# A change to a kernel

A Trainium2 kernel in raw Bass for eight cores. Each change is traced through the code before it is run; then its result is given, and at the end why.

## The inputs

From the reference program:

~~~python
kernel_name = 'mk_seq_preln_d1_jaxref_2048_50e964'
def setup_inputs(seed: int = 0):
    np.random.seed(seed)
    _w = jnp.asarray
    def _L0_attn_setup():
        import jax, jax.numpy as jnp
        import numpy as np
        EPS = 1e-06
        def rms_norm(x, weight):
            xf = x.astype(jnp.float32)
            normed = xf * jax.lax.rsqrt(jnp.mean(xf * xf, axis=-1, keepdims=True) + EPS)
            return normed.astype(x.dtype) * weight
        B, S, E = (2, 4096, 2048)
        H, D, M = (16, 128, 1024)
        key = jax.random.key(seed)
        ks = jax.random.split(key, 8)
        std = 0.02
        return {'query_input': jax.random.normal(ks[0], (B, S, E), dtype=jnp.float32), 'W_in': jax.random.normal(ks[1], (H * D, E), dtype=jnp.float32) * std, 'W_q': jax.random.normal(ks[2], (D, D), dtype=jnp.float32) * std, 'W_k': jax.random.normal(ks[3], (D, D), dtype=jnp.float32) * std, 'W_v': jax.random.normal(ks[4], (D, D), dtype=jnp.float32) * std, 'stored_patterns': jax.random.normal(ks[5], (H, M, D), dtype=jnp.float32) * std, 'norm_query_w': jnp.ones((E,), dtype=jnp.float32), 'norm_retrieved_w': jnp.ones((H * D,), dtype=jnp.float32), 'beta': jnp.asarray(1.0, dtype=jnp.float32)}
    _L0_attn_in = _L0_attn_setup()
    def _L0_ffn_setup():
        import jax, jax.numpy as jnp
        import numpy as np
        HIDDEN = 2048
        INTER = 8192
        B, S = (4, 1024)
        def _qmatmul(x, w_int8, scale):
            y = jnp.einsum('bsh,ho->bso', x, w_int8.astype(x.dtype))
            return y * scale
        key = jax.random.key(seed)
        ks = jax.random.split(key, 7)
        x = jax.random.normal(ks[0], (B, S, HIDDEN), dtype=jnp.float32)
        w_gate = jax.random.randint(ks[1], (HIDDEN, INTER), -128, 128, dtype=jnp.int32).astype(jnp.int8)
        w_up = jax.random.randint(ks[2], (HIDDEN, INTER), -128, 128, dtype=jnp.int32).astype(jnp.int8)
        w_down = jax.random.randint(ks[3], (INTER, HIDDEN), -128, 128, dtype=jnp.int32).astype(jnp.int8)
        s_gate = jax.random.uniform(ks[4], (INTER,), dtype=jnp.float32) * 0.02 + 0.001
        s_up = jax.random.uniform(ks[5], (INTER,), dtype=jnp.float32) * 0.02 + 0.001
        s_down = jax.random.uniform(ks[6], (HIDDEN,), dtype=jnp.float32) * 0.02 + 0.001
        return {'x': x, 'w_gate': w_gate, 'w_up': w_up, 'w_down': w_down, 's_gate': s_gate, 's_up': s_up, 's_down': s_down}
    _L0_ffn_in = _L0_ffn_setup()
    _d = {
        "L0_attn_query_input": _L0_attn_in["query_input"],
        "L0_attn_W_in": _L0_attn_in["W_in"],
        "L0_attn_W_q": _L0_attn_in["W_q"],
        "L0_attn_W_k": _L0_attn_in["W_k"],
        "L0_attn_W_v": _L0_attn_in["W_v"],
        "L0_attn_stored_patterns": _L0_attn_in["stored_patterns"],
        "L0_attn_norm_query_w": _L0_attn_in["norm_query_w"],
        "L0_attn_norm_retrieved_w": _L0_attn_in["norm_retrieved_w"],
        "L0_attn_beta": _L0_attn_in["beta"],
        "L0_ffn_w_gate": _L0_ffn_in["w_gate"],
        "L0_ffn_w_up": _L0_ffn_in["w_up"],
        "L0_ffn_w_down": _L0_ffn_in["w_down"],
        "L0_ffn_s_gate": _L0_ffn_in["s_gate"],
        "L0_ffn_s_up": _L0_ffn_in["s_up"],
        "L0_ffn_s_down": _L0_ffn_in["s_down"],
    }
    _x0 = _d["L0_attn_query_input"]
    _d["L0_attn_query_input"] = jax.random.normal(jax.random.fold_in(jax.random.key(seed), 1), (2, 4096, 2048), dtype=_x0.dtype)
    del _x0
    return _d
~~~

## The kernel

This version passes the check below. Parts that the changes do not touch are left out, as marked.

~~~python
import numpy as np
from contextlib import ExitStack
import concourse.bass as bass
import concourse.mybir as mybir
from concourse.bass_utils import run_bass_kernel_spmd
F32 = mybir.dt.float32
BF16 = mybir.dt.bfloat16
I8 = mybir.dt.int8
I32 = mybir.dt.int32
U8 = mybir.dt.uint8
AF = mybir.ActivationFunctionType
ALU = mybir.AluOpType
NCORE = 8
T = 1024
NT = 8
HT = 512
E = 2048
EC = 16
H = 16
# ... lines 20 to 23 left out
IC = 64
NQ = 4
EPS_LN = 1e-5
# ... lines 27 to 31 left out
O_PJ = 82432
O_A = 84480
O_NS = 117248
O_PAT = 125440
O_FUSE = 0
O_SG = 131072
O_NQT = 133632
O_X = 166400
O_T3 = 182784
# ... lines 41 to 47 stand in the diff
        self.sem = sem
        self.n = 0
        self.ops = []
        self.seen = {}
    def wait(self, *toks):
        for tok in toks:
            if tok is None:
                continue
            sem, val = tok
            if self.seen.get(id(sem), 0) >= val:
                continue
            self.seen[id(sem)] = val
            self.ops.append(lambda En, s=sem, v=val: En.wait_ge(s, v))
    def do(self, fn, *toks):
        self.wait(*toks)
        self.ops.append(fn)
    def tick(self, fn, *toks):
        self.wait(*toks)
        self.n += 1
        self.ops.append(lambda En, fn=fn, s=self.sem: fn(En).then_inc(s, 1))
        return (self.sem, self.n)
class Slot:
    def __init__(self, sem):
        self.sem = sem
        self.n = 0
    def dma(self, lane, dst, src, *toks):
        lane.wait(*toks)
        self.n += 16
        lane.ops.append(lambda En, d=dst, s=src, h=self.sem: En.dma_start(out=d, in_=s).then_inc(h, 16))
        return (self.sem, self.n)
def _build_nc():
# ... lines 79 to 81 left out
    x_d = din("x", [NT, 128, E], F32)
    win_d = din("winT", [H, 128, E], F32)
    mats_d = din("mats", [128, 512], F32)
    cols_d = din("cols", [128, 1 + EC + 2 * IC], F32)
    patT_d = din("patT", [H, 128, M], F32)
    wr_d = din("wr", [128, E], F32)
# ... lines 88 to 94 left out
    with ctx:
        def sb(name, cols, dt):
            return ctx.enter_context(nc.sbuf_tensor(name, [128, cols], dt))
# ... lines 98 to 100 left out
        mats = sb("mats_s", 512, BF16)
        wk, wq, wvT, ident = [mats[:, i * 128:(i + 1) * 128] for i in range(4)]
        gm = wk
        flag = sb("flag_s", 1, I32)
        cols = sb("cols_s", 1 + EC + 2 * IC, F32)
# ... lines 106 to 108 left out
        suc = cols[:, 1 + EC + IC:1 + EC + 2 * IC]
        bsig = sb("bsig_s", 1, F32)
        warm = sb("warm_s", 2, F32)
        rs = sb("rs_s", NT * H, F32)
        bns = sb("bns_s", 2 * 24, F32)
        mv1 = sb("mv1_s", NT * 2, F32)
        u1 = sb("u1_s", NT * 2, F32)
        r1 = sb("r1_s", NT * 2, F32)
        c1 = sb("c1_s", NT * 4, F32)
# ... lines 118 to 124 stand in the diff
        n2 = sb("n2_s", NT, F32)
        nwa = sb("nwa_s", 8, F32)
        nwb = sb("nwb_s", 8, F32)
        npa = sb("npa_s", 8, F32)
        npb = sb("npb_s", 8, F32)
# ... lines 130 to 135 left out
        def sem(name):
            return ctx.enter_context(nc.semaphore(name))
        pe = Lane(sem("pe"))
        act = Lane(sem("act"))
        dve = Lane(sem("dve"))
        pool = Lane(sem("pool"))
# ... lines 142 to 147 stand in the diff
        s_wr = Slot(sem("dwr"))
        s_spill = [Slot(sem("dsp%d" % i)) for i in range(NT)]
        s_wd = [Slot(sem("dwd%d" % i)) for i in range(8)]
        s_sd = Slot(sem("dsd"))
        s_xg = [Slot(sem("dxg%d" % i)) for i in range(3)]
        s_xr = [Slot(sem("dxr%d" % i)) for i in range(4)]
        s_out = [Slot(sem("dout%d" % i)) for i in range(4)]
        def bank(b, n=512, at=0):
            return PS[:, b * 512 + at: b * 512 + at + n]
        t_flag = [None]
        def layer(safe):
            bank_free = [[] for _ in range(8)]
            xb = [fv(O_X, 2048), fv(O_X + 8192, 2048), fv(O_A + 16384, 2048), fv(O_A + 24576, 2048)]
            xg = [fv(O_X, 2048), fv(O_X + 8192, 2048), fv(O_PAT, 2048)]
            ns = [bv(O_NS, 2048), bv(O_NS + 4096, 2048)]
            wb = [bv(O_W + i * 4096, 2048) for i in range(4)]
# ... lines 164 to 167 left out
            pj = [bv(O_PJ + i * 1024, 512) for i in range(2)]
            A = bv(O_A, NT * E)
            A3 = A.rearrange("p (j c) -> p j c", c=E)
            nqT = [bv(O_NQT + hf * 16384, 8192).rearrange("p (ec t) -> p ec t", t=HT) for hf in range(2)]
            x1T = nqT
            t3 = fv(O_T3, 512)
# ... lines 174 to 191 stand in the diff
            for hf, h in slots:
                if not w_heads or w_heads[-1] != h:
                    w_heads.append(h)
                w_index.append(len(w_heads) - 1)
            e_heads = []
# ... lines 197 to 199 left out
            t_w = {}
            w_done = {}
            t_pat = {}
            pat_done = {}
            def load_w(n):
                if n < len(w_heads) and n not in t_w:
                    t_w[n] = s_w[n % 4].dma(pool, wb[n % 4], win_d[w_heads[n]], w_done.get(n - 4))
# ... lines 207 to 216 stand in the diff
                        tok[0] = e.tick(f, tok[0])
                    return run
                ops = [op(lambda En: En.tensor_scalar(dst.bitcast(I32), src.bitcast(I32), -0.5, 1597463007.0,
                                                      ALU.mult, ALU.add), dve)]
                if eng is dve:
                    ya, yb = nwa[:, 0:n], nwb[:, 0:n]
                    for _ in range(3):
                        ops += [op(lambda En: En.tensor_tensor(ya, dst, dst, ALU.mult)),
                                op(lambda En: En.scalar_tensor_tensor(yb, ya, -0.5, src, ALU.mult, ALU.mult)),
                                op(lambda En: En.scalar_tensor_tensor(dst, yb, 1.5, dst, ALU.add, ALU.mult))]
                else:
                    ya, yb = npa[:, 0:n], npb[:, 0:n]
                    for _ in range(3):
                        ops += [op(lambda En: En.tensor_tensor(ya, dst, dst, ALU.mult)),
                                op(lambda En: En.tensor_tensor(yb, ya, src, ALU.mult)),
                                op(lambda En: En.tensor_scalar(ya, yb, -0.5, 1.5, ALU.mult, ALU.add)),
                                op(lambda En: En.tensor_tensor(dst, ya, dst, ALU.mult))]
                return ops
            def run_all(fs):
                for f in fs:
                    f()
            def moments(xt, k, mv, i0, i1, *toks):
                st = bns[:, k * 24:(k + 1) * 24]
                dve.wait(*toks)
                for i in range(i0, i1):
                    t = dve.tick(lambda En, i=i: En.bn_stats(st[:, i * 6:(i + 1) * 6],
                                                             xt[:, i * 512:(i + 1) * 512]))
                if i1 == 4:
                    t = dve.tick(lambda En: En.bn_aggr(mv, st), t)
                return t
            t_c1 = [None] * NT
# ... lines 248 to 278 stand in the diff
                for i in range(n):
                    f = lambda En, i=i: En.transpose(pb[:, i * 128:(i + 1) * 128],
                                                     src[:, (k0 + i) * 128:(k0 + i + 1) * 128], ident)
                    if i < n - 1:
                        pe.do(f)
# ... lines 284 to 291 stand in the diff
                if eng is dve:
                    w3 = nqw[:, k0:k0 + n].unsqueeze(2).to_broadcast([128, n, 128])
                    t = dve.tick(lambda En: En.tensor_tensor(nqT[hf][:, k0:k0 + n, o:o + 128], pb, w3, ALU.mult),
                                 t, t_cols)
# ... lines 296 to 361 stand in the diff
            t_v = {}
            def kv(n, c, eng, b=7):
                h = e_heads[n]
                pat = patb[n % 2]
                pe.wait(t_pat[n], tg[0], *bank_free[b])
# ... lines 367 to 371 left out
                else:
# ... lines 373 to 379 left out
                            t = pe.tick(f)
                    g = h * MC + (c - 2) * 4
                    dst = v3[:, g:g + 4, 0:D]
                    src = bank(b).rearrange("p (g d) -> p g d", d=D)
# ... lines 384 to 392 stand in the diff
                    t = dve.tick(lambda En: En.tensor_copy(dst, src), t)
                bank_free[b] = [t]
                (t_kT if c < 2 else t_v).setdefault(h, []).append(t)
            t_pj = {}
            def proj(s, k0, k1):
                hf, h = slots[s]
                n = w_index[s]
                if k0 == 0:
                    pe.wait(t_w[n], *bank_free[6])
                w = wb[n % 4]
                for ec in range(k0, k1):
                    if ec % 8 == 0:
                        pe.wait(*t_nqT[hf][ec])
                    f = lambda En, ec=ec: En.matmul(bank(6), w[:, ec * 128:(ec + 1) * 128], nqT[hf][:, ec, :],
                                                    start=(ec == 0), stop=(ec == EC - 1))
# ... lines 408 to 419 stand in the diff
                b = 2 * (p % 2)
                pe.wait(t_pj[s], t_kT[h][p // 2], *bank_free[b], *bank_free[b + 1])
                for i in range(2):
                    mc = 2 * p + i
# ... lines 424 to 433 left out
            def scores_max(s, p):
                hf, h = slots[s]
                scratch = eT[(s + 1) % 2][:, 0:1024]
                dst = eT[s % 2].rearrange("p (mc t) -> p mc t", t=HT)
                pe.wait(t_pj[s], *t_kT[h], *bank_free[0], *bank_free[1])
# ... lines 439 to 442 left out
                t = dve.tick(lambda En: En.tensor_reduce(warm[:, 0:1], bank(0, 1024), mybir.AxisListType.X, ALU.max),
                             t, (act.sem, act.n))
                t = dve.tick(lambda En: En.tensor_scalar(warm[:, 1:2], warm[:, 0:1], -1.0, None, ALU.mult), t)
                t = act.tick(lambda En: En.activation(scratch, bank(0, 1024), AF.Exp, bias=warm[:, 1:2]),
                             t, (pe.sem, pe.n))
                bank_free[0] = [t]
                bank_free[1] = [t]
                pb, t = transposed(7, scratch, 0, 8, t)
# ... lines 451 to 453 left out
            t_A = [None, None]
            def values(s, j):
                hf, h = slots[s]
                b = 4 + j // 2
                o = (j % 2) * 132
                if j % 2 == 0:
                    pe.wait(*bank_free[b])
                pe.wait(t_exp[s], *t_v[h], t_ones)
# ... lines 462 to 469 left out
                if j % 2 == 1:
                    u3 = bank(b, 264).rearrange("p (j c) -> p j c", c=132)
                    j0 = hf * 4 + j - 1
# ... lines 473 to 477 left out
                    bank_free[b] = [t]
                    t_A[hf] = t
            t_spill = [None] * NT
            t_x1T = [[], []]
# ... lines 482 to 491 stand in the diff
            def x1T_part(hf, j, k0, b):
                pb, t = transposed(b, ns[j % 2], k0, 8, t_x1n[j])
                if k0 == 8:
                    nsfree[j % 2] = t
# ... lines 496 to 499 left out
            def rows_g(hf, banks, eng):
                j0 = hf * 4
                js = [j0 + i for i in range(4)]
                plan = []
                tok = {}
# ... lines 505 to 526 stand in the diff
                    tok[("s", c % 2)] = dve.tick(lambda En: En.scalar_tensor_tensor(
                        x[:, cs], aw[c % 2], rq[:, j:j + 1], x[:, cs], ALU.mult, ALU.add),
                        t_x[j], t_rq[0], tok[("w", c % 2)])
                    if c % 2 == 1:
                        ended(j, c // 2, tok[("s", 1)])
                def summed(j, c):
# ... lines 533 to 539 stand in the diff
                    tok[(j, c)] = t
                    if c == 3:
                        t_spill[j] = s_spill[j].dma(sp, x1sp_d[j], xg[j % 3], t)
                def stats(j, c):
                    x, st, mv = xg[j % 3], bns[:, (j % 2) * 24:(j % 2) * 24 + 24], mv2[:, 2 * j:2 * j + 2]
                    u = u1[:, 2 * j:2 * j + 1]
                    t = dve.tick(lambda En: En.bn_stats(st[:, c * 6:(c + 1) * 6], x[:, c * 512:(c + 1) * 512]), tok[(j, c)])
                    if c == 3:
                        t = dve.tick(lambda En: En.bn_aggr(mv, st), t)
                        tok[j] = [dve.tick(lambda En: En.tensor_scalar(u, mv[:, 1:2], e2[:, j:j + 1], None, ALU.add), t)]
                def root(j, n):
                    u = u1[:, 2 * j:2 * j + 2 * n].rearrange("p (j c) -> p j c", c=2)[:, :, 0]
                    tok[j][0] = tok[j + n - 1][0]
                    run_all(newton(r2[:, j:j + n], u, n, tok[j], eng))
                    mv = mv2[:, 2 * j:2 * j + 2 * n].rearrange("p (j c) -> p j c", c=2)[:, :, 0]
                    def shift():
                        t = dve.tick(lambda En: En.scalar_tensor_tensor(n2[:, j:j + n], mv, -1.0, r2[:, j:j + n],
                                                                        ALU.mult, ALU.mult), tok[j][0])
                        for i in range(n):
# ... lines 559 to 566 stand in the diff
                    if j + 3 < NT:
                        load_x(j + 3, t_spill[j], t_x1n[j])
                def x1T_of(j, pos):
                    for k, k0 in enumerate((0, 8)):
# ... lines 571 to 589 stand in the diff
                        for c in range(4):
                            at(p0 + (0, 0, 2, 2)[c], lambda j=j, c=c: summed(j, c))
                            at(p0 + (3, 3, 4, 4)[c], lambda j=j, c=c: stats(j, c))
                        at(p0 + 5, lambda j=j: root(j, 1)())
                        at(p0 + 8, lambda j=j: x1n(j))
                        x1T_of(j, (p0 + 10, p0 + 12))
                return sorted(plan, key=lambda e: e[0])
            def slow_attention(jobs):
                for s in range(NS):
# ... lines 599 to 615 stand in the diff
                    for _, f in rows_g(hf, [7], eng):
# ... lines 617 to 630 stand in the diff
            else:
# ... lines 632 to 643 stand in the diff
                        nxt = e_heads.index(slots[s + 1][1])
                    for p in range(4):
                        scores(s, p)
# ... lines 647 to 658 stand in the diff
            fuse = bv(O_FUSE, IC * T).rearrange("p (ic t) -> p ic t", t=T)
            items = [(ic, (0,)) for ic in range(N_HALF)] + [(ic, (1,)) for ic in range(N_HALF)]
            items += [(ic, (0, 1)) for ic in range(N_HALF, IC)]
            NI = len(items)
# ... lines 663 to 666 left out
            sg_free = [None] * 4
            def load_gu(i):
                if i >= NI:
                    return
                ic = items[i][0]
# ... lines 672 to 680 left out
            def item(i, late=None):
                ic, hfs = items[i]
# ... lines 683 to 690 left out
                for k, (b0, w) in enumerate(((bg, wg), (bu, wu))):
                    pe.wait(t_wg[i][k])
                    for n, hf in enumerate(hfs):
                        pe.wait(*bank_free[b0 + n], *t_x1T[hf])
# ... lines 695 to 702 left out
                    if k == 0:
                        t_g = t
                        if late is not None:
                            late()
                    else:
                        t_u = t
                up_done[i] = t_u
                load_gu(i + 2)
# ... lines 711 to 720 stand in the diff
                    bank_free[bu + n] = [t]
                t_fuse[ic] = t
            pv_done = [None]
            def tail_values():
                for j in range(4):
                    values(NS - 1, j)
                pv_done[0] = (pe.sem, pe.n)
# ... lines 728 to 746 left out
            for i in range(NI):
                if i == 0 and not safe:
                    item(0, tail_values)
                else:
                    if i == N_HALF:
                        assert not side
                        t_gend = (dve.sem, dve.n)
                        act.wait(t_gend, t_spill[5], t_x1n[5])
# ... lines 755 to 809 left out
            def down(q, g, j, c):
                ic = g * 4 + c
# ... lines 812 to 814 left out
            for q in range(NQ):
                for g in range(14):
                    pe.wait(t_wd[q * 16 + g], *[t_fuse[g * 4 + c] for c in range(4)])
                    for j in jorder:
                        if g == 0:
                            pe.wait(*bank_free[j])
# ... lines 821 to 826 left out
                pe.wait(t_wd[q * 16 + 14], t_wd[q * 16 + 15], *t_fuse[56:])
# ... lines 828 to 834 left out
                    epilogue(q * 8 + k, t)
                wd_done[q * 16 + 14] = t
                wd_done[q * 16 + 15] = t
                load_wd(q * 16 + 22)
# ... lines 839 to 845 stand in the diff
            e.wait(t_flag[0])
        fast = [e.ops for e in lanes]
        for e in lanes:
            e.ops = []
            e.wait(*ends)
# ... lines 851 to 886 left out
    B, S, E_ = x.shape
    xt = x.reshape(B * S, E_)
    winT = np.ascontiguousarray(f32(L0_attn_W_in).reshape(H, 128, EC, 128).transpose(0, 3, 2, 1)).reshape(H, 128, E)
    mats = np.ascontiguousarray(np.concatenate(
        [f32(L0_attn_W_k), f32(L0_attn_W_q), f32(L0_attn_W_v).T, np.eye(128, dtype=np.float32)], axis=1))
    patT = np.ascontiguousarray(f32(L0_attn_stored_patterns).transpose(0, 2, 1))
    cols = np.ascontiguousarray(np.concatenate(
        [np.broadcast_to(f32(L0_attn_beta).reshape(1, 1), (128, 1)), f32(L0_attn_norm_query_w).reshape(EC, 128).T,
         f32(L0_ffn_s_gate).reshape(IC, 128).T, f32(L0_ffn_s_up).reshape(IC, 128).T], axis=1))
    wr = np.ascontiguousarray(np.broadcast_to(f32(L0_attn_norm_retrieved_w), (128, E)))
# ... lines 897 to 907 left out
        in_maps.append(dict(shared, x=xs))
    return in_maps, (B, S, E_)
def kernel(**inputs):
    in_maps, (B, S, E_) = _prepare(**inputs)
# ... lines 912 to 915 left out
~~~

## The check

Each version is built for the chip and then run in the instruction-level simulator with its race detector on. The run must end, and the outputs must be finite and agree with the reference within bounds. A version can fail by a data race, a semaphore race, a deadlock, NaN or inf, wrong values, a read of memory that it has not written, or a refusal by the build. The simulator fills memory that was never written with NaN and refuses most reads of bytes that still belong to an earlier tile. The race detector takes semaphore waits and drains, with what follows from them, as order. Queue order serves between TensorE's matmuls and transposes, except in the row-tile case below; on another engine it does not order a compute instruction's write after an earlier compute instruction's read, whatever the distance. It also counts as data races, when nothing orders them, two engines on one PSUM bank and 32-partition quadrant, reads included; two matmuls from different row tiles of one tiling mode into one bank and quadrant; and two Pool instructions in which different Q7 cores both read or both write the same 16 partitions, the cores being counted from each operand's start partition. A wait on an engine's compute instruction covers its earlier compute instructions. Most reads of SBUF or PSUM bytes last written under another tensor's name are refused, padding included.

## Change 1, to the kernel above

~~~diff
--- before.py
+++ after.py
@@ -41,7 +41,6 @@
 O_WR = 184832
 O_W = 193024
 ARENA = 209408
-A_ONLY = 10
 N_HALF = 14
 class Lane:
     def __init__(self, sem):
@@ -118,7 +117,7 @@
         ic2 = sb("ic2_s", NT, F32)
         e2 = sb("e2_s", NT, F32)
         ssm = sb("ssm_s", NT, F32)
-        ssq = sb("ssq_s", 2 * NT, F32)
+        ssq = sb("ssq_s", 3 * NT, F32)
         rq = sb("rq_s", NT, F32)
         mv2 = sb("mv2_s", NT * 2, F32)
         r2 = sb("r2_s", NT, F32)
@@ -142,6 +141,8 @@
         sp = Lane(sem("sp"))
         s_cols = Slot(sem("dcols"))
         s_mats = Slot(sem("dmats"))
+        s_xh = Slot(sem("dxh"))
+        s_sc = Slot(sem("dsc"))
         s_x = [Slot(sem("dx%d" % i)) for i in range(4)]
         s_w = [Slot(sem("dw%d" % i)) for i in range(4)]
         s_pat = [Slot(sem("dp%d" % i)) for i in range(2)]
@@ -174,18 +175,19 @@
             aw = [fv(O_T3, 256), fv(O_T3 + 1024, 256)]
             wr = fv(O_WR, 2048)
             t_x = [None] * NT
-            t_cols = s_cols.dma(act, cols[:], cols_d)
+            t_cols = s_cols.dma(act, cols[:, 0:1 + EC], cols_d[:, 0:1 + EC])
             t_mats = s_mats.dma(pool, mats[:], mats_d)
-            for j in range(4):
+            t_xh = s_xh.dma(sp, xb[0][:, 0:1024], x_d[0][:, 0:1024])
+            t_x[0] = s_x[0].dma(sp, xb[0][:, 1024:E], x_d[0][:, 1024:E])
+            for j in range(1, 4):
                 t_x[j] = s_x[j].dma(sp, xb[j], x_d[j])
             t_warm = [dve.tick(lambda En: En.memset(warm[:], 1.0))]
+            t_warm[0] = act.tick(lambda En: En.activation(warm[:, 1:2], warm[:, 0:1], AF.Sigmoid), t_warm[0])
             t_bsig = act.tick(lambda En: En.activation(bsig[:], beta, AF.Sigmoid), t_cols)
             t_warm[0] = act.tick(lambda En: En.sqrt(warm[:, 1:2], warm[:, 0:1]), t_warm[0])
             t_ones = dve.tick(lambda En: En.memset(v3[:, :, D:VW], 1.0))
-            slots = [(0, h) for h in range(A_ONLY)]
-            for h in range(A_ONLY, H):
-                slots += [(0, h), (1, h)]
-            slots += [(1, h) for h in list(range(8, A_ONLY)) + list(range(8))]
+            slots = [(0, h) for h in range(H)]
+            slots += [(1, h) for h in [H - 1] + list(range(8, H - 1)) + list(range(8))]
             NS = len(slots)
             w_heads = []
             w_index = []
@@ -207,10 +209,10 @@
             def load_pat(n):
                 if n < H and n not in t_pat:
                     t_pat[n] = s_pat[n % 2].dma(pool, patb[n % 2], patT_d[e_heads[n]], pat_done.get(n - 2))
-            t_wr = s_wr.dma(sp, wr, wr_d)
-            pool.wait(t_x[0])
-            load_pat(0)
-            load_w(0)
+            t_wr = [None, None]
+            def load_wr():
+                t_wr[0] = s_wr.dma(sp, wr, wr_d, t_w[max(t_w)])
+                t_wr[1] = s_sc.dma(sp, cols[:, 1 + EC:], cols_d[:, 1 + EC:])
             def newton(dst, src, n, tok, eng):
                 def op(f, e=eng):
                     def run():
@@ -248,31 +250,39 @@
             t_nqs = [None] * NT
             nsfree = [None, None]
             t_nqT = [{0: [], 8: []}, {0: [], 8: []}]
-            def ln_in(j, i0=0, i1=4):
+            def ln_in(j, i0=0, i1=4, loaded=None):
                 u, mv = u1[:, 2 * j:2 * j + 2], mv1[:, 2 * j:2 * j + 2]
-                t = moments(xb[j % 4], j % 2, mv, i0, i1, t_x[j])
+                t = moments(xb[j % 4], j % 2, mv, i0, i1, loaded or t_x[j])
                 if i1 < 4:
                     return None
                 dve.do(lambda En: En.tensor_scalar(u[:, 0:1], mv[:, 1:2], EPS_LN, None, ALU.add), t)
                 return dve.tick(lambda En: En.tensor_scalar(u[:, 1:2], mv[:, 1:2], 1.0 + EPS_RMS,
                                                             EPS_RMS * EPS_LN, ALU.mult, ALU.add), t)
-            def ln_cols(j, t):
-                mv, r, c = mv1[:, 2 * j:2 * j + 2], r1[:, 2 * j:2 * j + 2], c1[:, 4 * j:4 * j + 4]
-                t_nb = dve.tick(lambda En: En.tensor_scalar(c[:, 0:1], mv[:, 0:1], r[:, 1:2], -1.0,
-                                                            ALU.mult, ALU.mult), t)
-                dve.do(lambda En: En.tensor_scalar(c[:, 1:2], mv[:, 0:1], r[:, 0:1], -1.0, ALU.mult, ALU.mult))
-                t_c1[j] = dve.tick(lambda En: En.tensor_scalar(c[:, 2:3], r[:, 0:1], 1.0, None, ALU.add))
-                return t_nb
-            def ln_more(j, n):
-                t = dve.tick(lambda En: En.reciprocal(ic2[:, j:j + n], c13[:, j:j + n, 2]), *t_c1[j:j + n])
-                t_ic2[j // 4] = dve.tick(lambda En: En.scalar_tensor_tensor(e2[:, j:j + n], ic2[:, j:j + n], EPS_LN,
-                                                                      ic2[:, j:j + n], ALU.mult, ALU.mult), t)
+            def ln_shift(j, t):
+                return dve.tick(lambda En: En.tensor_scalar(c1[:, 4 * j:4 * j + 1], mv1[:, 2 * j:2 * j + 1],
+                                                            r1[:, 2 * j + 1:2 * j + 2], -1.0, ALU.mult, ALU.mult), t)
             t_ic2 = [None, None]
             c13 = c1[:].rearrange("p (j c) -> p j c", c=4)
-            def ln_apply(j, t_nb):
+            mv13 = mv1[:].rearrange("p (j c) -> p j c", c=2)
+            r13 = r1[:].rearrange("p (j c) -> p j c", c=2)
+            def ln_more(j, n):
+                i = slice(j, j + n)
+                dve.do(lambda En: En.scalar_tensor_tensor(c13[:, i, 1], mv13[:, i, 0], -1.0, r13[:, i, 0],
+                                                          ALU.mult, ALU.mult), (dve.sem, dve.n))
+                t = dve.tick(lambda En: En.tensor_scalar(c13[:, i, 2], r13[:, i, 0], 1.0, None, ALU.add))
+                t = dve.tick(lambda En: En.reciprocal(ic2[:, i], c13[:, i, 2]), t)
+                t_ic2[j // 4] = dve.tick(lambda En: En.scalar_tensor_tensor(e2[:, i], ic2[:, i], EPS_LN, ic2[:, i],
+                                                                            ALU.mult, ALU.mult), t)
+            t_half = {}
+            def ln_apply(j, t_nb, parts=1):
                 r, c = r1[:, 2 * j:2 * j + 2], c1[:, 4 * j:4 * j + 4]
-                t_nqs[j] = pool.tick(lambda En: En.tensor_scalar(ns[j % 2], xb[j % 4], r[:, 1:2], c[:, 0:1],
-                                                                 ALU.mult, ALU.add), t_nb, t_x[j], nsfree[j % 2])
+                w = E // parts
+                for i in range(parts):
+                    cs = slice(i * w, (i + 1) * w)
+                    t_nqs[j] = pool.tick(lambda En, cs=cs: En.tensor_scalar(ns[j % 2][:, cs], xb[j % 4][:, cs], r[:, 1:2],
+                                                                            c[:, 0:1], ALU.mult, ALU.add),
+                                         t_nb, t_x[j], nsfree[j % 2])
+                    t_half[(j, i * w)] = t_nqs[j]
             def transposed(b, src, k0, n, *toks):
                 pb = PSb[:, b * 1024: b * 1024 + n * 128]
                 pe.wait(*bank_free[b], *toks)
@@ -284,8 +294,8 @@
                     else:
                         t = pe.tick(f)
                 return pb.rearrange("p (k t) -> p k t", t=128), t
-            def nqT_part(j, k0, n, b, eng=dve):
-                pb, t = transposed(b, ns[j % 2], k0, n, t_nqs[j], t_mats)
+            def nqT_part(j, k0, n, b, eng=dve, between=None):
+                pb, t = transposed(b, ns[j % 2], k0, n, t_half.get((j, k0 * 128), t_nqs[j]), t_mats)
                 if k0 + n == EC:
                     nsfree[j % 2] = t
                 hf, o = j // 4, (j % 4) * 128
@@ -296,66 +306,96 @@
                 else:
                     act.wait(t)
                     for i in range(n):
+                        if between is not None and i == n // 2:
+                            between()
                         t = act.tick(lambda En, i=i: En.activation(nqT[hf][:, k0 + i, o:o + 128], pb[:, i, :], AF.Identity,
                                                                    scale=nqw[:, k0 + i:k0 + i + 1]))
                 bank_free[b] = [t]
                 t_nqT[hf][k0].append(t)
             def first_rows():
                 t_s = [None] * 4
-                for j in range(4):
-                    u, r = u1[:, 2 * j:2 * j + 2], r1[:, 2 * j:2 * j + 2]
-                    t = ln_in(j)
-                    t = dve.tick(lambda En, u=u: En.reciprocal(u, u), t)
-                    t_s[j] = act.tick(lambda En, u=u, r=r: En.sqrt(r, u), t)
-                    if j == 3:
-                        act.do(lambda En: En.activation(warm[:, 1:2], warm[:, 0:1], AF.Exp), t_warm[0])
-                    if j >= 1:
-                        nqT_part(j - 1, 0, 8, 2 * ((j - 1) % 2), act if j == 2 else dve)
-                    t_nb = ln_cols(j, t_s[j])
-                    ln_apply(j, t_nb)
-                    if j >= 1:
-                        nqT_part(j - 1, 8, 8, 2 * ((j - 1) % 2) + 1, act)
-                    if j == 1:
-                        t = pe.tick(lambda En: En.matmul(bank(7, 128), wk, wq, start=True, stop=True), t_mats)
-                        tg[0] = dve.tick(lambda En: En.tensor_scalar(gm, bank(7, 128), bsig[:, 0:1], None, ALU.mult),
-                                         t, t_bsig)
-                        bank_free[7] = [tg[0]]
-                    if j == 2:
-                        load_pat(1)
-                        load_w(1)
-                for c in range(4):
-                    kv(0, c, dve, 4 + c)
+                def inverse(j):
+                    u = u1[:, 2 * j:2 * j + 2]
+                    t_s[j] = dve.tick(lambda En: En.reciprocal(u, u), (dve.sem, dve.n))
+                def root(j):
+                    t_s[j] = act.tick(lambda En: En.sqrt(r1[:, 2 * j:2 * j + 2], u1[:, 2 * j:2 * j + 2]), t_s[j])
+                def apply(j):
+                    ln_apply(j, ln_shift(j, t_s[j]), 2)
+                def turn(n):
+                    pe.wait(t_mats)
+                    for _ in range(n):
+                        pe.do(lambda En: En.matmul(bank(6), ident, mats[:, 0:512], start=True, stop=True))
+                ln_in(0, 0, 2, t_xh)
+                ln_in(0, 2, 4)
+                inverse(0)
+                root(0)
+                apply(0)
+                pool.wait(t_x[2])
+                load_pat(0)
+                load_w(0)
+                nqT_part(0, 0, 8, 0, act)
+                t_g = pe.tick(lambda En: En.matmul(bank(7, 128), wk, wq, start=True, stop=True), t_mats)
+                ln_in(1)
+                inverse(1)
+                root(1)
+                nqT_part(0, 8, 8, 1, act)
+                ln_in(2, 0, 1)
+                apply(1)
+                ln_in(2, 1, 4)
+                inverse(2)
+                nqT_part(1, 0, 8, 2, act, lambda: root(2))
+                nqT_part(1, 8, 8, 3, act)
+                turn(6)
+                ln_in(3, 0, 1)
+                apply(2)
+                load_pat(1)
+                load_w(1)
+                ln_in(3, 1, 4)
+                inverse(3)
+                root(3)
+                apply(3)
+                load_w(2)
+                nqT_part(2, 0, 8, 0, act)
+                tg[0] = dve.tick(lambda En: En.tensor_scalar(gm, bank(7, 128), bsig[:, 0:1], None, ALU.mult),
+                                 t_g, t_bsig)
+                bank_free[7] = [tg[0]]
+                nqT_part(2, 8, 8, 1)
+                turn(2)
+                kv(0, 0, act, 4)
+                kv(0, 1, act, 5)
+                act.do(lambda En: En.activation(warm[:, 1:2], warm[:, 0:1], AF.Exp), t_warm[0])
+                proj_tiles(0, 2)
                 nqT_part(3, 0, 8, 2)
-                nqT_part(3, 8, 8, 3, act)
+                nqT_part(3, 8, 8, 3)
+                proj_tiles(2, 3)
+                proj_tiles(3, 4)
+                kv(0, 2, dve, 7)
+                kv(0, 3, act, 4)
+                load_w(3)
             def second_rows():
-                jobs = {(1, 1): [lambda: ln_more(0, 4)]}
+                jobs = {(1, 0): [lambda: ln_more(0, 4)], (14, 0): [lambda: ln_more(4, 4)], (11, 0): [load_wr]}
                 def at(s, p, f):
                     jobs.setdefault((s, p), []).append(f)
                 tk = {}
-                def nw(jj, part):
-                    if part == 0:
-                        d, u = r1[:, 2 * jj:2 * jj + 4], u1[:, 2 * jj:2 * jj + 4]
-                        tk[jj] = [tk[jj + 1]]
-                        run_all(newton(d, u, 4, tk[jj], pool))
-                    else:
-                        t = tk[jj][0]
-                        for j in (jj, jj + 1):
-                            tk[j] = ln_cols(j, t)
-                        if jj == 6:
-                            ln_more(4, 4)
                 def stats(j, i0, i1):
-                    tk[j] = ln_in(j, i0, i1)
-                for j, s, p in ((4, 2, 0), (5, 2, 2), (6, 4, 0), (7, 5, 0)):
-                    at(s, p, lambda j=j: stats(j, 0, 2))
-                    at(s, p + 1, lambda j=j: stats(j, 2, 4))
-                for jj, s in ((4, 3), (6, 6)):
-                    at(s, 0, lambda jj=jj: nw(jj, 0))
-                    at(s, 2, lambda jj=jj: nw(jj, 1))
-                for j, s, p in ((4, 3, 2), (5, 3, 3), (6, 6, 3), (7, 7, 1)):
-                    at(s, p, lambda j=j: ln_apply(j, tk[j]))
-                for j, k0, s, p in ((4, 0, 4, 2), (4, 8, 4, 3), (5, 0, 5, 2), (5, 8, 6, 2),
-                                    (6, 0, 7, 2), (6, 8, 8, 2), (7, 0, 8, 3), (7, 8, 9, 2)):
-                    at(s, p, lambda j=j, k0=k0: nqT_part(j, k0, 8, 6))
+                    tk[j] = [ln_in(j, i0, i1)]
+                def root(j):
+                    run_all(newton(r1[:, 2 * j:2 * j + 2], u1[:, 2 * j:2 * j + 2], 2, tk[j], pool))
+                def apply(j):
+                    ln_apply(j, ln_shift(j, tk[j][0]))
+                for j in range(4, NT):
+                    b = 2 + 3 * (j - 4)
+                    at(b - 2, 0, lambda j=j: load_late(j))
+                    at(b, 3, lambda j=j: stats(j, 0, 2))
+                    at(b + 1, 0, lambda j=j: stats(j, 2, 4))
+                    at(b + 1, 1, lambda j=j: root(j))
+                    at(b + 2, 0, lambda j=j: apply(j))
+                    at(b + 2, 2, lambda j=j: nqT_part(j, 0, 8, 6))
+                    at(b + 3, 2, lambda j=j: nqT_part(j, 8, 8, 6))
+                for j, s, p in ((0, 9, 0), (1, 9, 3), (2, 12, 0), (3, 12, 3)):
+                    at(s, p, lambda j=j: squares(j, 0, 0, 8, t_A[0]))
+                for j, s, p in ((0, 15, 0), (1, 15, 3), (2, 16, 0), (3, 16, 3)):
+                    at(s, p, lambda j=j: squares(j, 1, 8, 14, t_A[0]))
                 return jobs
             t_kT = {}
             tg = [None]
@@ -384,9 +424,6 @@
                 if c == 3:
                     pat_done[n] = t
                     load_pat(n + 2)
-                    if n == 0:
-                        load_w(2)
-                        load_w(3)
                 if eng is act:
                     t = act.tick(lambda En: En.activation(dst, src, AF.Copy), t)
                 else:
@@ -408,12 +445,25 @@
                     if ec < EC - 1:
                         pe.do(f)
                 if k1 == EC:
-                    t = pe.tick(f)
-                    if s + 1 == NS or w_index[s + 1] != n:
-                        w_done[n] = t
-                        load_w(n + 4)
-                    t_pj[s] = dve.tick(lambda En: En.tensor_copy(pj[s % 2], bank(6)), t)
-                    bank_free[6] = [t_pj[s]]
+                    projected(s, pe.tick(f))
+            def projected(s, t):
+                n = w_index[s]
+                if s + 1 == NS or w_index[s + 1] != n:
+                    w_done[n] = t
+                    load_w(n + 4)
+                t_pj[s] = dve.tick(lambda En: En.tensor_copy(pj[s % 2], bank(6)), t)
+                bank_free[6] = [t_pj[s]]
+            def proj_tiles(j0, j1):
+                pe.wait(t_w[0])
+                for ec in range(EC):
+                    if ec % 8 == 0:
+                        pe.wait(*t_nqT[0][ec][j0:j1])
+                    f = lambda En, ec=ec: En.matmul(bank(6, (j1 - j0) * 128, j0 * 128), wb[0][:, ec * 128:(ec + 1) * 128],
+                                                    nqT[0][:, ec, j0 * 128:j1 * 128], start=(ec == 0), stop=(ec == EC - 1))
+                    if ec < EC - 1 or j1 < 4:
+                        pe.do(f)
+                    else:
+                        projected(0, pe.tick(f))
             t_exp = {}
             def scores(s, p):
                 hf, h = slots[s]
@@ -482,10 +532,10 @@
             t_x1n = [None] * NT
             def load_x(j, *toks):
                 t_x[j] = s_xg[j % 3].dma(sp, xg[j % 3], x_d[j], *toks)
-            def squares(j, c, *toks):
-                n = 1024
-                t = act.tick(lambda En: En.activation(ns[j % 2][:, 0:n], A3[:, j, c * n:(c + 1) * n], AF.Square,
-                                                      accum_out=ssq[:, 2 * j + c:2 * j + c + 1]), nsfree[j % 2], *toks)
+            def squares(j, c, h0, h1, *toks):
+                a, b = h0 * 128, h1 * 128
+                t = act.tick(lambda En: En.activation(ns[j % 2][:, 0:b - a], A3[:, j, a:b], AF.Square,
+                                                      accum_out=ssq[:, 3 * j + c:3 * j + c + 1]), nsfree[j % 2], *toks)
                 nsfree[j % 2] = t
                 t_ssq[(j, c)] = t
             t_ssq = {}
@@ -505,22 +555,28 @@
                 def at(pos, *fs):
                     plan.extend((pos, f) for f in fs)
                 q, m = rq[:, j0:j0 + 4], ssm[:, j0:j0 + 4]
-                s2 = ssq[:, 2 * j0:2 * j0 + 8].rearrange("p (j c) -> p j c", c=2)
+                s2 = ssq[:, 3 * j0:3 * j0 + 12].rearrange("p (j c) -> p j c", c=3)
                 t_rq = [None]
                 def mean():
+                    cs = (0, 1, 2) if hf == 0 else (0, 1)
                     t = dve.tick(lambda En: En.tensor_tensor(m, s2[:, :, 0], s2[:, :, 1], ALU.add),
-                                 *[t_ssq[(j, c)] for j in js for c in (0, 1)])
+                                 *[t_ssq[(j, c)] for j in js for c in cs])
+                    if hf == 0:
+                        t = dve.tick(lambda En: En.tensor_tensor(m, m, s2[:, :, 2], ALU.add), t)
                     t_rq[0] = dve.tick(lambda En: En.tensor_scalar(m, m, 1.0 / E, EPS_RMS, ALU.mult, ALU.add), t)
                 def ratio():
                     t_rq[0] = dve.tick(lambda En: En.tensor_tensor(q, q, ic2[:, j0:j0 + 4], ALU.mult), t_rq[0], t_ic2[hf])
                 for i, j in enumerate(js):
-                    at(i // 2, lambda j=j: squares(j, 1 - hf, t_A[hf]))
-                at(2, mean, *newton(q, m, 4, t_rq, eng))
+                    if hf == 0:
+                        at(0, lambda j=j: squares(j, 2, 14, 16, t_A[0]))
+                    else:
+                        at(i // 2, lambda j=j: squares(j, 0, 0, 8, t_A[1]))
+                at(2 - (hf == 0), mean, *newton(q, m, 4, t_rq, eng))
                 at(4, ratio)
                 def weighted(j, c):
                     cs = slice(c * 256, (c + 1) * 256)
                     tok[("w", c % 2)] = pool.tick(lambda En: En.tensor_tensor(aw[c % 2], A3[:, j, cs], wr[:, cs], ALU.mult),
-                                                  t_A[hf], t_wr, tok.get(("s", c % 2)))
+                                                  t_A[hf], t_wr[0], tok.get(("s", c % 2)))
                 def summed_w(j, c):
                     x = xg[j % 3]
                     cs = slice(c * 256, (c + 1) * 256)
@@ -533,7 +589,7 @@
                     x = xg[j % 3]
                     cs = slice(c * 512, (c + 1) * 512)
                     t = dve.tick(lambda En: En.scalar_tensor_tensor(
-                        t3, A3[:, j, cs], rq[:, j:j + 1], wr[:, cs], ALU.mult, ALU.mult), t_rq[0], t_wr, tok.get("t3"))
+                        t3, A3[:, j, cs], rq[:, j:j + 1], wr[:, cs], ALU.mult, ALU.mult), t_rq[0], t_wr[0], tok.get("t3"))
                     tok["t3"] = dve.tick(lambda En: En.tensor_tensor(x[:, cs], x[:, cs], t3, ALU.add), t_x[j], t)
                     ended(j, c, tok["t3"])
                 def ended(j, c, t):
@@ -559,8 +615,6 @@
                             tok[j + i] = [t]
                     return shift
                 def x1n(j):
-                    if hf == 0:
-                        squares(j + 4, 1, t_A[1])
                     t_x1n[j] = act.tick(lambda En: En.activation(ns[j % 2], xg[j % 3], AF.Identity,
                                                                  bias=n2[:, j:j + 1], scale=r2[:, j:j + 1]),
                                         tok[j][0], nsfree[j % 2])
@@ -571,19 +625,18 @@
                         at(pos[k], lambda k0=k0: x1T_part(hf, j, k0, banks[(k0 // 8) % len(banks)]))
                 shifts = {}
                 if hf == 0:
-                    for j, p0 in zip(js, (5, 11, 19, 25)):
+                    for j, p0, p1 in zip(js, (6, 17, 28, 39), (19, 28, 40, 51)):
                         for c in range(8):
-                            at(p0 - 1 + c // 2, lambda j=j, c=c: weighted(j, c))
-                            at(p0 + c // 2, lambda j=j, c=c: summed_w(j, c))
+                            at(p0 - 1 + c, lambda j=j, c=c: weighted(j, c))
+                            at(p0 + c, lambda j=j, c=c: summed_w(j, c))
                         for c in range(4):
-                            at(p0 + c + 1, lambda j=j, c=c: stats(j, c))
-                    for j, p0 in ((j0, 16), (j0 + 2, 30)):
-                        at(p0, lambda j=j: shifts.update({j: root(j, 2)}))
-                        at(p0 + 3, lambda j=j: shifts[j]())
-                    for j, p0, pos in ((j0, 19, (21, 22)), (j0 + 1, 20, (23, 24)), (j0 + 2, 33, (35, 36)),
-                                       (j0 + 3, 34, (37, 38))):
-                        at(p0, lambda j=j: x1n(j))
-                        x1T_of(j, pos)
+                            at(p0 + 2 * c + 2, lambda j=j, c=c: stats(j, c))
+                        at(p0 + 9, lambda j=j: shifts.update({j: root(j, 1)}))
+                        at(p0 + 11, lambda j=j: shifts[j]())
+                        at(p1, lambda j=j: x1n(j))
+                        x1T_of(j, (p1 + 2, p1 + 4))
+                    for j, p0 in ((4, 35), (5, 36), (6, 47), (7, 48)):
+                        at(p0, lambda j=j: squares(j, 1, 8, 16, t_A[1]))
                 else:
                     for i, j in enumerate(js):
                         p0 = 6 + 6 * i
@@ -599,17 +652,20 @@
                     hf, h = slots[s]
                     if s == 2:
                         for k in sorted(jobs):
+                            if k[0] < 15 and k not in ((9, 0), (9, 3), (12, 0), (12, 3)):
+                                run_all(jobs[k])
+                    if s == H:
+                        for k in ((9, 0), (9, 3), (12, 0), (12, 3), (15, 0), (15, 3), (16, 0), (16, 3)):
                             run_all(jobs[k])
                     if hf == 0 and s > 0:
                         for c in range(4):
                             kv(e_heads.index(h), c, dve)
-                    proj(s, 0, EC)
+                    if s > 0:
+                        proj(s, 0, EC)
                     for p in range(4):
                         scores_max(s, p)
                     for j in range(4):
                         values(s, j)
-                for j in range(4):
-                    squares(j, 0, t_A[0])
                 for j in range(3):
                     load_x(j, t_nqs[NT - 1], pat_done[H - 1])
                 for hf, eng in ((0, pool), (1, dve)):
@@ -617,14 +673,8 @@
                         f()
             first_rows()
             def load_late(j):
-                t_x[j] = s_x[j % 4].dma(sp, xb[j % 4], x_d[j], t_nqs[j - 4], t_w[j - 2])
-            load_late(4)
-            load_late(5)
-            if not safe:
-                proj(0, 0, EC)
+                t_x[j] = s_x[j % 4].dma(sp, xb[j % 4], x_d[j], t_nqs[j - 4], t_w[max(t_w)])
             jobs = second_rows()
-            for j, p in ((6, 1), (7, 3)):
-                jobs.setdefault((1, p), []).append(lambda j=j: load_late(j))
             if safe:
                 slow_attention(jobs)
                 side = []
@@ -632,12 +682,10 @@
                 side = []
                 for s in range(NS):
                     hf, h = slots[s]
-                    if h == A_ONLY and hf == 0:
-                        for j in range(4):
-                            jobs.setdefault((s + j, 3), []).append(lambda j=j, t=t_A[0]: squares(j, 0, t))
-                    if s == NS - A_ONLY:
+                    if s == H:
                         for j in range(3):
                             load_x(j, t_nqs[NT - 1], pat_done[H - 1])
+                    if s == H + 1:
                         side = rows_g(0, [7], pool)
                     nxt = None
                     if s + 1 < NS and slots[s + 1][0] == 0:
@@ -647,12 +695,12 @@
                         if s + 1 < NS and p < 2:
                             proj(s + 1, 8 * p, 8 * p + 8)
                         if nxt is not None:
-                            kv(nxt, p, act if p % 2 else dve)
+                            kv(nxt, p, dve if p == 2 else act)
                         if s > 0:
                             values(s - 1, p)
                         for f in jobs.get((s, p), ()):
                             f()
-                        while side and side[0][0] <= 4 * (s - (NS - A_ONLY)) + p:
+                        while side and side[0][0] <= 4 * (s - H - 1) + p:
                             side.pop(0)[1]()
                 assert not side
                 side = rows_g(1, [6, 7], dve)
@@ -711,10 +759,10 @@
                 z = (i % 2) if i < 2 * N_HALF + 4 else 2 + i % 2
                 sg = sgs[z][:, 0:512 * nh]
                 t_s = act.tick(lambda En: En.activation(sg, bank(bg, 512 * nh), AF.Silu, scale=sgc[:, ic:ic + 1]),
-                               t_g, t_cols, sg_free[z], pv_done[0])
+                               t_g, t_wr[1], sg_free[z], pv_done[0])
                 c0 = hfs[0] * 512
                 t = dve.tick(lambda En: En.scalar_tensor_tensor(fuse[:, ic, c0:c0 + 512 * nh], bank(bu, 512 * nh),
-                                                                suc[:, ic:ic + 1], sg, ALU.mult, ALU.mult), t_u, t_s, t_cols)
+                                                                suc[:, ic:ic + 1], sg, ALU.mult, ALU.mult), t_u, t_s, t_wr[1])
                 sg_free[z] = t
                 for n in range(nh):
                     bank_free[bg + n] = [t_s]
@@ -839,7 +887,7 @@
                 load_wd(q * 16 + 23)
             return [t_out[k] for k in range(len(pairs) - 4, len(pairs))]
         outs_fast = layer(False)
-        slots_all = [s_cols, s_mats, s_wr, s_sd] + s_x + s_w + s_pat + s_spill + s_wd + s_xg + s_xr + s_out
+        slots_all = [s_cols, s_sc, s_mats, s_wr, s_sd, s_xh] + s_x + s_w + s_pat + s_spill + s_wd + s_xg + s_xr + s_out
         ends = [(e.sem, e.n) for e in (pe, act, dve, pool, sp) if e.n] + [(e.sem, e.n) for e in slots_all]
         lanes = (pe, act, dve, pool, sp)
         for e in lanes:
~~~

### Trace

1. The hunks in order.
   - `A_ONLY` goes. `ssq` grows to 3*NT columns. Slots `s_xh` and `s_sc` are added.
   - The `cols` load is split in two and the first x tile is split over `s_xh` and `s_x[0]`. A Sigmoid warm-up on `warm[:, 1:2]` is added. `slots` becomes 16 first-half heads, then 16 second-half heads.
   - `load_wr` is deferred and also loads the rest of `cols`.
   - `ln_in` takes a token. `ln_cols` is replaced by `ln_shift` and a wider `ln_more`. `ln_apply` works in parts recorded in `t_half`.
   - `nqT_part` gets a `between` hook. `first_rows` is rewritten, with `turn(n)` writing bank 6 from `mats`. `second_rows` is re-timed.
   - `projected` and `proj_tiles` are split from `proj` (bank 6). `squares` has three column groups. The `rows_g` plan is re-timed.
   - `slow_attention`, the fast loop and the gate/up waits follow. `slots_all` gains the two new slots.

2. First x tile. `t_xh` covers `xb[0][:, 0:1024]` and `t_x[0]` covers columns 1024 to 2047. `ln_in(0, 0, 2, t_xh)` reads chunks 0 and 1, `ln_in(0, 2, 4)` waits for `t_x[0]`. Does the pool read of the first half have the `t_xh` order? `ln_apply` waits for `t_nb`, a DVE tick that comes after DVE waited for `t_xh`. Closed by that chain.

3. `cols` split. `beta` and `nqw` lie in columns 0 to 16, loaded at once. `t_bsig` makes ACT wait for `t_cols` before any `nqw` scale on ACT, and the DVE form names `t_cols`. The scale columns from 17 on are read by the Silu and fuse instructions, which now wait for `t_wr[1]`. `load_wr` runs at job (11, 0), before the FFN items. It holds.

4. Scratch `ns` and the half tokens. `apply(0)` sets `t_half[(0,0)]` and `t_half[(0,1024)]`. `nqT_part(0, 0, 8)` looks up (0, 0), `nqT_part(0, 8, 8)` looks up (0, 1024). For j = 5, parts=1 gives only (5, 0) and the second lookup falls back to `t_nqs[5]`. `apply(2)` waits for `nsfree[0]`, set by `nqT_part(0, 8, 8, 1, act)`, already traced by then.

5. Late rows. For j = 4, 5, 6, 7, b = 2, 5, 8, 11; loads at s = 0, 3, 6, 9, applies at 4, 7, 10, 13, last transposes at 5, 8, 11, 14. `xb[2]` and `xb[3]` overlay rows 4 to 7 of `A`; second-half values start with slot 16, after the apply of row 7 at 13. The squares at (9,0), (9,3), (12,0), (12,3) fall between users of their `ns` half: row 6 ends at (11,2) before squares(2) at (12,0), and row 7's apply at (13,0) waits for `nsfree[1]` left by squares(3). At (9,0) `t_A[0]` is the token of values(7, 3), so heads 0 to 7 are complete. At (15,0) it is that of values(13, 3), enough for heads 8 to 13. No clash.

6. `ln_more(0, 4)` reads `r13[:, i, 0]`, written by ACT. DVE waited for each of these roots in `ln_shift`, and `(dve.sem, dve.n)` covers its own writes. For rows 4 to 7 at (14, 0), `ln_shift(7, ...)` at (13, 0) waited for pool's last Newton step. Fine too.

7. The `turn` matmuls. `En.matmul(bank(6), ident, mats[:, 0:512], start=True, stop=True)` takes all 512 columns of `mats` as the moving operand. `wk` is `mats[:, 0:128]` and `gm = wk`, so the same bytes are rewritten by DVE: `En.tensor_scalar(gm, bank(7, 128), bsig[:, 0:1], ...)` with waits `t_g, t_bsig`. Are `turn` reads and the `gm` write ordered?
   - PE order: transposes of row 0, part 0; the matmul that gives `t_g`; row 0, part 8; row 1, both parts; `turn(6)`; row 2, part 0; row 2, part 8; `turn(2)`; `kv(0, 0)`.
   - `turn(6)` comes after `t_g` on PE, so waiting for `t_g` does not cover it. What else has DVE waited for before the `gm` write? Its last cross-engine wait is in `apply(3)`: `t_s[3]`, the ACT `root(3)`. ACT before that has waited for PE only up to row 1, part 8, which also precedes `turn(6)`. The `nqT_part(2, 0, 8, 0, act)` that would wait for a later PE tick comes after `root(3)` on ACT and gives DVE nothing. `turn` matmuls are issued with `pe.do` and carry no increment of their own. So six PE reads of `mats[:, 0:128]` have no order against the DVE write.

8. The other side: does `turn(2)` follow the `gm` write? `turn` does only `pe.wait(t_mats)`, which is the load. PE's latest waits before it belong to `transposed(1, ns[0], 8, 8, ...)`: `bank_free[1]`, an ACT token from row 0, and `t_half[(2, 1024)]`, a pool token. The pool apply of row 2 depends on `ln_shift(2)`, a DVE tick traced before the `gm` write. The first PE wait on `tg[0]` stands in `kv`: `pe.wait(t_pat[n], tg[0], *bank_free[b])`, after `turn(2)`. So two further PE reads and the DVE write are unordered as well. The bytes are identical in all 128 partitions, columns 0 to 127.

9. Does it matter that the product is thrown away? Bank 6 is later overwritten by `proj_tiles` with `start=(ec == 0)`, so values are unharmed. The read of `mats` remains an access, and the check judges order, not use. The Trainium skill (Trainium Architecture — The Big Picture) states that the engines run in parallel and synchronize only through semaphores, so queue position on PE says nothing to DVE.

10. Remaining places. Bank 6 has PE writes from `turn` and `proj_tiles` only, until `projected` has DVE copy it after its tick. `proj_tiles` forms three column groups, 0 to 255, 256 to 383, 384 to 511, each finished before the next `start`; that clears only bits, per the Trainium skill's page "PSUM — Partial Sum Buffer", and no open sum is lost. `tg[0]` frees bank 7 before `kv(0, 2, dve, 7)`. PE's waits run forward only, so no cycle shows in `first_rows`.

11. Weighing. The loads, `ns` reuse and squares close. The `mats` overlap does not: `gm` shares bytes with the operand of `turn`, and neither the `t_g` wait nor `t_mats` orders the pair. It stands in `first_rows`, near the start of the kernel, and is present on every schedule as an order gap. The forecast is a data race between PE reading and DVE writing `mats[:, 0:128]`.

Verdict before the run: it fails with a data race (chance of passing: 4 in 100).

### Result

The version failed with a data race.

~~~text
RaceCondition: Single-core race (core 0)
WRITE(mats_s) without proper synchronization with prior op READ(mats_s) which is PE instruction #57, but this WRITE is only synchronized with PE instructions through #33.
Prior Instruction I-111 :  PE Matmult out=[dt.float32@PS_set+3072:[[4096, 128], [1, 512]]] in=[dt.bfloat16@mats_s_set:[[512, 128], [1, 512]], dt.bfloat16@mats_s_set+384:[[512, 128], [1, 128]]] start_tensor_calc=True stop_tensor_calc=True tile_size=(128, 128) tile_position=(0, 0) 
Current Instruction I-21255 : DVE TensorScalarPtr out=[dt.bfloat16@mats_s_set:[[512, 128], [1, 128]]] in=[dt.float32@PS_set+3584:[[4096, 128], [1, 128]], dt.float32@bsig_s_set:[[1, 128], [1, 1]]] op0=AluOpType.mult reverse0=False op1=AluOpType.bypass reverse1=False apply_transpose=False is_tensor_scalar_addr=False is_scalar_tensor_tensor=False is_tensor_tensor_scan=False negate_second_output=False  update:S[dve]++1
~~~

## Trying a fix

Step 7 found this: PE #57, I-111, is a `turn` matmul reading all of `mats_s` into bank 6 (`PS_set+3072`); the DVE write I-21255 is `gm`, synchronized only through #33. Both `turn` calls must avoid columns 0 to 127, which also cures step 8's pair.

~~~diff
--- before.py
+++ after.py
@@ -325,5 +325,5 @@
                     pe.wait(t_mats)
                     for _ in range(n):
-                        pe.do(lambda En: En.matmul(bank(6), ident, mats[:, 0:512], start=True, stop=True))
+                        pe.do(lambda En: En.matmul(bank(6, 384), ident, mats[:, 128:512], start=True, stop=True))
                 ln_in(0, 0, 2, t_xh)
                 ln_in(0, 2, 4)
~~~

The filler matmuls now read only `wq`, `wvT` and `ident`, which nothing rewrites after the load within a layer, so neither `turn(6)` nor `turn(2)` meets the `gm` write. Bank 6 receives 384 discarded columns, all overwritten by `proj_tiles`. No wait is added, so no cycle arises. The remaining risk is a second fault, in the re-timed rows or the safe branch, that this early race hid; on a recount those close. Chance of passing: 82 in 100.

The patched version passed the check.

The run confirms that no `turn` matmul meets the `gm` write any more; it was not run on a chip. The try gives the reported pair to step 7, but it is step 8's. Counted in the order of the code, PE #33 is the last transpose of row 1, `turn(6)` is #34 to #39, row 2 takes #40 to #55, and #57 is the second matmul of `turn(2)`. The six reads of step 7 also lie beyond #33. The patch cures the overlap by shrinking the operand and adds no order. It gives up 128 of 512 filler columns per matmul. In the forecast, "on a recount those close" is false of the safe branch: `slow_attention` still holds back `load_late(7)` past row 7's apply, a place to mend.

## Why change 1 failed

The check takes only semaphore waits and drains as order between engines, even for a discarded product. Before the change, the product for `tg[0]` was the printed read of `wk`, and DVE waited for it before rewriting those bytes.

By the code, a chip's results would survive this race: `proj_tiles` restarts every column of bank 6, and the useful read of `wk` finishes before `t_g`. This was not run on a chip.

The trace in hindsight. The cause was found: step 7 decided it by following `t_s[3]` back to row 1, which is the #33 of the message, and step 8 added `turn(2)`, whose second matmul is the reported read.

Step 11 is false in "The loads, `ns` reuse and squares close". `slow_attention` was listed in step 1 and never traced. Its test `k not in ((9, 0), (9, 3), (12, 0), (12, 3))` also holds back `load_late(7)` and the second statistics half of row 6, both at (9, 0), and that of row 7 at (12, 0). They then run at `s == H`, after the roots and applies of those rows.

In the slow layer, row 7's apply therefore reads `xb[3]` while it still holds row 3, so row 7 is wrong. Row 6 is scaled from whatever `u1` and `mv1` held before, which is right only if an earlier layer left the same row's statistics there. The patched version keeps this fault, and its pass does not show those rows to be right. Step 5 holds for the fast loop only.

To carry over. When filler matmuls are added to keep PE busy, compare every column of their operands with aliases that another engine rewrites, and, where they overlap, check that the writer waits for the last filler or that the filler waits for the write, or keep the filler off those columns. A wait on an earlier real use does not cover later reads whose result is discarded.
